# A change to a kernel

A Trainium2 kernel in Tile for eight cores. Each change is traced through the code before it is run; then its result is given, and at the end why.

## The inputs

From the reference program:

~~~python
kernel_name = 'mk_adaln_d1_jaxref_r8_dfd153'
~~~

The reference program's inputs, by name, type and shape, before any split over the cores:

~~~text
L0_attn_hidden_states: bfloat16 [2, 2048, 128]
L0_attn_Wq: bfloat16 [128, 128]
L0_attn_bq: bfloat16 [128]
L0_attn_Wk: bfloat16 [128, 128]
L0_attn_bk: bfloat16 [128]
L0_attn_Wv: bfloat16 [128, 128]
L0_attn_bv: bfloat16 [128]
L0_attn_Wo: bfloat16 [128, 128]
L0_attn_bo: bfloat16 [128]
L0_attn_Wtq: bfloat16 [2, 128]
L0_attn_btq: bfloat16 [2]
L0_attn_Wfq: bfloat16 [128, 2]
L0_attn_bfq: bfloat16 [128]
L0_ffn_router_w: bfloat16 [16, 128]
L0_ffn_bias: bfloat16 [16]
L0_ffn_gate_w: bfloat16 [16, 128, 128]
L0_ffn_up_w: bfloat16 [16, 128, 128]
L0_ffn_down_w: bfloat16 [16, 128, 128]
L0_ffn_sh_gate_w: bfloat16 [128, 256]
L0_ffn_sh_up_w: bfloat16 [128, 256]
L0_ffn_sh_down_w: bfloat16 [256, 128]
L0_c: bfloat16 [2, 128]
L0_wmod: bfloat16 [128, 768]
~~~

## The kernel

This version passes the check below.

~~~python
import numpy as np
import ml_dtypes
import concourse.bass as bass
import concourse.tile as tile
from concourse import mybir
F32 = mybir.dt.float32
BF = mybir.dt.bfloat16
FH = mybir.dt.float16
I32 = mybir.dt.int32
ALU = mybir.AluOpType
ACT = mybir.ActivationFunctionType
AX = mybir.AxisListType
P = 128
NTOK = 2048
CAUSAL = 2.0 ** 40
STEEP = 2.0 ** 60
WEDGE = 2.0 ** -12
L_MIN = 1.0e-28
L_MAX = 1.0e28
POOL_UNITS = (0, 2, 4)
ACT_UNITS = (7, 10, 12, 14, 16)
KEY_STEPS = {4: 2, 6: 3}
POOL_GROUPS = (1, 2, 3, 4, 5, 6, 7, 8)
def input_shard_spec():
    return {
        "L0_attn_hidden_states": ("core_a", None, None),
        "L0_c": ("core_a", None),
    }
def _const_masks():
    p = np.arange(P)
    diff = p[:, None] - p[None, :]
    incl = np.where(diff > 0, -0.5 * CAUSAL, 0.0)
    strict = np.where(diff >= 0, -0.5 * CAUSAL, 0.0)
    return np.concatenate([incl] * 4 + [strict] * 3, axis=1).astype(ml_dtypes.bfloat16)
def _const_sel():
    sel = np.zeros((P, 2, P), np.float32)
    for i in range(2):
        sel[[3 + i, 8 + i, 10 + i], i, :] = 1.0
    return sel.reshape(P, 2 * P).astype(ml_dtypes.bfloat16)
def _const_tri():
    tri = (np.arange(4)[:, None] > np.arange(4)[None, :]).astype(np.float32).reshape(1, 16)
    return np.repeat(tri * -1e-30, P, axis=0).astype(np.float32)
def kernel(tc, ins, outs):
    nc = tc.nc
    V, S, G, T, SY = nc.vector, nc.scalar, nc.gpsimd, nc.tensor, nc.sync
    out = outs[0]
    mk_dram = nc.inline_tensor(_const_masks(), name="cst_mk")
    sel_dram = nc.inline_tensor(_const_sel(), name="cst_sel")
    tri_dram = nc.inline_tensor(_const_tri(), name="cst_tri")
    with (
        tc.tile_pool(name="sb", bufs=1) as sb,
        tc.tile_pool(name="wk", bufs=2) as wk,
        tc.tile_pool(name="ps", bufs=1, space=bass.MemoryType.PSUM) as ps,
    ):
        def st(name, shape, dt=F32):
            return sb.tile(shape, dt, name=name)
        NB = {"S": 3, "D": 2, "c": 2, "m": 1}
        def pt(tag, shape=(P, 512), dt=F32):
            return ps.tile(list(shape), dt, tag=tag, name="ps_" + tag, bufs=NB[tag])
        x_sb = st("x_sb", [P, 4, 4, P], BF)
        xv = ins["L0_attn_hidden_states"][:].rearrange("b (s p r) d -> (b p) s r d", s=4, p=P)
        c_col = st("c_col", [P, 1], BF)
        wmod = st("wmod", [P, 6 * P], BF)
        tq = st("tq", [P, 2], BF)
        SY.dma_start(out=x_sb[:, 0], in_=xv[:, 0])
        SY.dma_start(out=c_col[:], in_=ins["L0_c"][:].rearrange("a d -> d a"))
        SY.dma_start(out=x_sb[:, 1], in_=xv[:, 1])
        SY.dma_start(out=wmod[:], in_=ins["L0_wmod"][:, :])
        SY.dma_start(out=x_sb[:, 2:4], in_=xv[:, 2:4])
        SY.dma_start(out=tq[:], in_=ins["L0_attn_Wtq"][:].rearrange("q d -> d q"))
        Wq = st("Wq", [P, P], BF)
        Wk = st("Wk", [P, P], BF)
        Wv = st("Wv", [P, P], BF)
        Wo = st("Wo", [P, P], BF)
        bcol = st("bcol", [P, 2], BF)
        SY.dma_start(out=Wq[:], in_=ins["L0_attn_Wq"][:, :])
        SY.dma_start(out=Wk[:], in_=ins["L0_attn_Wk"][:, :])
        SY.dma_start(out=Wo[:], in_=ins["L0_attn_Wo"][:, :])
        SY.dma_start(out=Wv[:], in_=ins["L0_attn_Wv"][:, :])
        sel = st("sel", [P, 2, P], BF)
        SY.dma_start(out=sel[:].rearrange("p k q -> p (k q)"), in_=sel_dram[:])
        SY.dma_start(out=bcol[:, 0:1], in_=ins["L0_attn_bq"][:].unsqueeze(1))
        rw = st("rw", [16, P], BF)
        SY.dma_start(out=rw[:], in_=ins["L0_ffn_router_w"][:, :])
        mtab = st("mtab", [P, 7, P], BF)
        SY.dma_start(out=mtab[:].rearrange("p k q -> p (k q)"), in_=mk_dram[:])
        btq = st("btq", [P, 2], BF)
        SY.dma_start(out=btq[:], in_=ins["L0_attn_btq"][:].partition_broadcast(P))
        SY.dma_start(out=bcol[:, 1:2], in_=ins["L0_attn_bv"][:].unsqueeze(1))
        wf_rows = st("wf_rows", [2, P], BF)
        SY.dma_start(out=wf_rows[:], in_=ins["L0_attn_Wfq"][:].rearrange("d q -> q d"))
        bofq = st("bofq", [P, 2, P], BF)
        SY.dma_start(out=bofq[:, 0, :], in_=ins["L0_attn_bo"][:].partition_broadcast(P))
        SY.dma_start(out=bofq[:, 1, :], in_=ins["L0_attn_bfq"][:].partition_broadcast(P))
        ebias = st("ebias", [P, 16], BF)
        SY.dma_start(out=ebias[:], in_=ins["L0_ffn_bias"][:].partition_broadcast(P))
        tri = st("tri", [P, 16])
        SY.dma_start(out=tri[:], in_=tri_dram[:])
        gw = st("gw", [P, 18, P], BF)
        uw = st("uw", [P, 18, P], BF)
        dw = st("dw", [P, 18, P], BF)
        SY.dma_start(out=gw[:, 16:18, :], in_=ins["L0_ffn_sh_gate_w"][:].rearrange("d (e f) -> d e f", e=2))
        SY.dma_start(out=uw[:, 16:18, :], in_=ins["L0_ffn_sh_up_w"][:].rearrange("d (e f) -> d e f", e=2))
        SY.dma_start(out=dw[:, 16:18, :], in_=ins["L0_ffn_sh_down_w"][:].rearrange("(e f) d -> f e d", e=2))
        SY.dma_start(out=gw[:, 0:16, :], in_=ins["L0_ffn_gate_w"][:].rearrange("e d f -> d e f"))
        SY.dma_start(out=uw[:, 0:16, :], in_=ins["L0_ffn_up_w"][:].rearrange("e d f -> d e f"))
        SY.dma_start(out=dw[:, 0:16, :], in_=ins["L0_ffn_down_w"][:].rearrange("e f d -> f e d"))
        order = {mybir.EngineType.PE, mybir.EngineType.Activation, mybir.EngineType.DVE, mybir.EngineType.Pool}
        manual = tc.manual_schedule(engines=order)
        manual.__enter__()
        cc = V.partition_id() % 4
        epsb = st("epsb", [P, 4])
        V.memset(epsb[:], 1e-5)
        eps1 = st("eps1", [P, 1])
        V.tensor_copy(out=eps1[:], in_=epsb[:, bass.ds(cc, 1)])
        ident_t = st("ident_t", [P, P], BF)
        ident = ident_t[:]
        G.memset(ident_t[:], 0.0)
        G.affine_select(out=ident_t[:], in_=ident_t[:], pattern=[[-1, P]], base=0, channel_multiplier=1,
                        compare_op=ALU.not_equal, fill=1.0)
        onesN = st("onesN", [P, P])
        G.memset(onesN[:], 1.0 / NTOK)
        ident_h = st("ident_h", [P, P], FH)
        G.tensor_copy(out=ident_h[:], in_=ident)
        fq = st("fq", [P, 4, 32], BF)
        G.memset(fq[:], 0.0)
        G.memset(fq[:, :, 14:16], 1.0)
        fk = st("fk", [P, 16, 32], BF)
        G.memset(fk[:], 0.0)
        G.memset(fk[:, :, 2:3], 1.0)
        G.memset(fk[:, :, 7:8], 1.0)
        half4 = st("half4", [P, 4])
        G.memset(half4[:], -0.5)
        xf = x_sb[:].rearrange("p s r d -> p (s r) d")
        z = st("z", [P, 16, P], FH)
        def z_slab(s):
            ts_ = slice(4 * s, 4 * s + 4)
            G.tensor_tensor(out=z[:, ts_], in0=xf[:, ts_],
                            in1=xf[:, ts_, P - 1:P].broadcast_to([P, 4, P]), op=ALU.subtract)
        def scale_slab(s):
            ts_ = slice(4 * s, 4 * s + 4)
            G.tensor_tensor(out=z[:, ts_], in0=z[:, ts_], in1=ms[:, ts_, 1:2].broadcast_to([P, 4, P]), op=ALU.mult)
            G.memset(z[:, ts_, P - 1:P], 1.0)
        z_slab(0)
        negI = st("negI", [P, P], BF)
        G.tensor_scalar(out=negI[:], in0=ident, scalar1=-1.0, scalar2=None, op0=ALU.mult)
        fqT = st("fqT", [P, 512], BF)
        G.memset(fqT[:], 0.0)
        fkT = st("fkT", [P, 4, 4, P], BF)
        G.memset(fkT[:], 0.0)
        S.preload_act_table_set("natural_log_exp_and_others")
        ce = st("ce", [P, 1])
        S.activation(out=ce[:], in_=c_col[:], func=ACT.Exp, scale=-1.0)
        bst = st("bst", [P, 16, 6])
        def stats(t0, t1):
            for t in range(t0, t1):
                V.bn_stats(out=bst[:, t], in_=xf[:, t])
        stats(0, 1)
        ce1 = st("ce1", [P, 1])
        V.tensor_scalar(out=ce1[:], in0=ce[:], scalar1=1.0, scalar2=None, op0=ALU.add)
        stats(1, 2)
        V.reciprocal(out=ce1[:], in_=ce1[:])
        stats(2, 3)
        cs = st("cs", [P, 1])
        V.tensor_tensor(out=cs[:], in0=ce1[:], in1=c_col[:], op=ALU.mult)
        stats(3, 4)
        cs2 = st("cs2", [P, 2], BF)
        V.tensor_copy(out=cs2[:, 0:1], in_=cs[:])
        stats(4, 5)
        V.tensor_tensor(out=cs2[:, 1:2], in0=cs[:], in1=cs2[:, 0:1], op=ALU.subtract)
        stats(5, 8)
        xT = st("xT", [P, 4, 4, P], BF)
        def transp(s):
            tp = pt("S" if s < 3 else "D", (P, 4, P), BF)
            for r in range(4):
                T.transpose(tp[:, r], x_sb[:, s, r], ident)
            return tp
        tps = [transp(0), transp(1)]
        modC = pt("m")
        for n, k in enumerate((1, 0, 3, 4)):
            for i in range(2):
                T.matmul(modC[:, n:n + 1], lhsT=wmod[:, k * P:(k + 1) * P], rhs=cs2[:, i:i + 1],
                         start=i == 0, stop=i == 1)
        S.copy(out=xT[:, 0], in_=tps[0][:])
        S.copy(out=xT[:, 1], in_=tps[1][:])
        S.preload_act_table_set("sqrt_and_others")
        mcol = st("mcol", [P, 4])
        V.tensor_copy(out=mcol[:], in_=modC[:, 0:4])
        sa_c = mcol[:, 1:2]
        sb_c = mcol[:, 2:3]
        stats(8, 9)
        ca1_c = st("ca1_c", [P, 1])
        V.tensor_scalar(out=ca1_c[:], in0=mcol[:, 0:1], scalar1=1.0, scalar2=None, op0=ALU.add)
        cb1_c = st("cb1_c", [P, 1])
        V.tensor_scalar(out=cb1_c[:], in0=mcol[:, 3:4], scalar1=1.0, scalar2=None, op0=ALU.add)
        w32 = st("w32", [P, 2])
        V.tensor_scalar(out=w32[:], in0=tq[:], scalar1=ca1_c[:], scalar2=None, op0=ALU.mult)
        tps += [transp(2)]
        mw = pt("m")
        T.matmul(mw[:, 0:2], lhsT=onesN[:], rhs=w32[:], start=True, stop=True)
        tps += [transp(3)]
        modA = pt("c")
        for i in range(2):
            T.matmul(modA[:, 0:384], lhsT=cs2[:, i:i + 1].broadcast_to([P, P]), rhs=wmod[:, 0:384], start=i == 0,
                     stop=False, skip_group_check=True)
            T.matmul(modA[:, 384:512], lhsT=cs2[:, i:i + 1].broadcast_to([P, P]), rhs=wmod[:, 640:768], start=False,
                     stop=i == 1, skip_group_check=True)
        dropM = st("dropM", [P, P])
        G.tensor_scalar(out=dropM[:], in0=ident, scalar1=-1.0 / P, scalar2=None, op0=ALU.add)
        G.memset(dropM[:, P - 1:P], 0.0)
        z_slab(1)
        Wq32 = st("Wq32", [P, P])
        G.tensor_copy(out=Wq32[:], in_=Wq[:])
        z_slab(2)
        ca1_r = st("ca1_r", [P, P])
        S.copy(out=xT[:, 2], in_=tps[2][:])
        S.copy(out=xT[:, 3], in_=tps[3][:])
        S.activation(out=ca1_r[:], in_=modA[:, P:2 * P], func=ACT.Identity, bias=1.0)
        mods = st("mods", [P, 4 * P])
        S.copy(out=mods[:], in_=modA[:])
        gab = st("gab", [P, 2, P])
        mod_g = mods[:, 2 * P:4 * P].rearrange("p (k d) -> p k d", k=2)
        stats(9, 11)
        whl = st("whl", [P, 2, 2], FH)
        V.scalar_tensor_tensor(out=w32[:], in0=mw[:, 0:2], scalar=-float(NTOK) / P, in1=w32[:], op0=ALU.mult,
                               op1=ALU.add)
        stats(11, 12)
        V.tensor_copy(out=whl[:, 0], in_=w32[:])
        stats(12, 13)
        V.tensor_tensor(out=whl[:, 1], in0=w32[:], in1=whl[:, 0], op=ALU.subtract)
        stats(13, 15)
        x_own = st("x_own", [P, 4, P], BF)
        V.tensor_copy(out=x_own[:].unsqueeze(2), in_=x_sb[:, :, bass.ds(cc, 1), :])
        stats(15, 16)
        mq = pt("D", (P, 16, 2, 2))
        for t in range(16):
            T.matmul(mq[:, t], lhsT=xT[:, t // 4, t % 4], rhs=whl[:], start=True, stop=True)
        tpo = pt("c", (P, P + 16), BF)
        T.transpose(tpo[:, 0:P], Wo[:], ident)
        T.transpose(tpo[:, P:P + 16], rw[:], ident[0:16, 0:16])
        WoT = st("WoT", [P, P], BF)
        rwT = st("rwT", [P, 16], BF)
        S.copy(out=WoT[:], in_=tpo[:, 0:P])
        S.activation(out=gab[:], in_=mod_g, func=ACT.Abs, scale=2.0)
        mB = pt("m")
        T.matmul(mB[:, 0:P], lhsT=Wv[:], rhs=WoT[:], start=True, stop=True)
        tq32 = st("tq32", [P, 2])
        G.tensor_copy(out=tq32[:], in_=tq[:])
        bq32 = st("bq32", [P, 1])
        G.tensor_copy(out=bq32[:], in_=bcol[:, 0:1])
        ms = st("ms", [P, 16, 2])
        dm = st("dm", [P, 16])
        vs = st("vs", [P, 16])
        sm = st("sm", [P, 16])
        V.tensor_tensor(out=dm[:], in0=bst[:, :, 1], in1=bst[:, :, 4], op=ALU.subtract)
        V.tensor_tensor(out=vs[:], in0=bst[:, :, 2], in1=bst[:, :, 5], op=ALU.add)
        V.scalar_tensor_tensor(out=dm[:], in0=dm[:], scalar=32.0, in1=dm[:], op0=ALU.mult, op1=ALU.mult)
        G.tensor_tensor(out=sm[:], in0=bst[:, :, 1], in1=bst[:, :, 4], op=ALU.add)
        V.tensor_tensor(out=vs[:], in0=vs[:], in1=dm[:], op=ALU.add)
        G.tensor_scalar(out=ms[:, :, 0], in0=sm[:], scalar1=0.5, scalar2=None, op0=ALU.mult)
        sd = st("sd", [P, 16])
        S.activation(out=sd[:], in_=vs[:], func=ACT.Sqrt, scale=1.0 / P, bias=eps1[:])
        mBs = st("mBs", [P, P])
        S.copy(out=mBs[:], in_=mB[:, 0:P])
        S.copy(out=rwT[:], in_=tpo[:, P:P + 16])
        S.preload_act_table_set("natural_log_exp_and_others")
        wks = st("wks", [P, P])
        wsum = st("wsum", [P, 1])
        mqs = st("mqs", [P, 16, 2])
        V.tensor_reduce(out=mqs[:], in_=mq[:].rearrange("p t i k -> p t k i"), axis=AX.X, op=ALU.add)
        V.scalar_tensor_tensor(out=wks[:], in0=ca1_r[:], scalar=float(P) ** -0.5, in1=Wk[:], op0=ALU.mult,
                               op1=ALU.mult, accum_out=wsum[:])
        V.reciprocal(out=ms[:, :, 1], in_=sd[:])
        qa = st("qa", [P, 16, 2])
        V.tensor_tensor(out=qa[:], in0=mqs[:], in1=ms[:, :, 1:2].broadcast_to([P, 16, 2]), op=ALU.mult)
        V.tensor_scalar(out=wsum[:], in0=wsum[:], scalar1=1.0 / P, scalar2=None, op0=ALU.mult)
        mm = pt("D", (P, 16, 2))
        T.matmul(mm[:], lhsT=onesN[:], rhs=qa[:], start=True, stop=True)
        V.tensor_scalar(out=wks[:], in0=wks[:], scalar1=wsum[:], scalar2=None, op0=ALU.subtract)
        mA = pt("m")
        T.matmul(mA[:, 0:P], lhsT=Wq32[:], rhs=wks[:], start=True, stop=True)
        gsg = st("gsg", [P, 2, P])
        V.tensor_scalar(out=gsg[:], in0=mod_g, scalar1=0.0, scalar2=-0.5, op0=ALU.is_ge, op1=ALU.add)
        lnh = st("lnh", [P, 16])
        t1 = st("t1", [P, P])
        t2 = st("t2", [P, P])
        mso = st("mso", [P, 4, 2])
        V.tensor_copy(out=mso[:].unsqueeze(2),
                      in_=ms[:].rearrange("p (s r) k -> p s r k", s=4)[:, :, bass.ds(cc, 1), :])
        mean = st("mean", [P, 2])
        V.tensor_reduce(out=mean[:], in_=mm[:].rearrange("p t k -> p k t"), axis=AX.X, op=ALU.add)
        nmr = st("nmr", [P, 4])
        G.tensor_tensor(out=nmr[:], in0=mso[:, :, 0], in1=mso[:, :, 1], op=ALU.mult)
        G.tensor_scalar(out=nmr[:], in0=nmr[:], scalar1=-1.0, scalar2=None, op0=ALU.mult)
        F = st("F", [P, 16, 5])
        m4 = st("m4", [P, 16, 4])
        V.tensor_tensor(out=F[:, :, 0:2], in0=qa[:], in1=mean[:].unsqueeze(1).broadcast_to([P, 16, 2]),
                        op=ALU.subtract)
        V.scalar_tensor_tensor(out=m4[:, :, 0:2], in0=F[:, :, 0:2], scalar=-0.5, in1=F[:, :, 0:2], op0=ALU.mult,
                               op1=ALU.mult)
        V.scalar_tensor_tensor(out=F[:, :, 3], in0=F[:, :, 0], scalar=-WEDGE, in1=F[:, :, 1], op0=ALU.mult,
                               op1=ALU.add)
        V.tensor_tensor(out=F[:, :, 2], in0=m4[:, :, 0], in1=m4[:, :, 1], op=ALU.add)
        V.scalar_tensor_tensor(out=F[:, :, 4], in0=F[:, :, 0], scalar=WEDGE, in1=F[:, :, 1], op0=ALU.mult,
                               op1=ALU.add)
        Fo = st("Fo", [P, 4, 5])
        V.tensor_copy(out=Fo[:].unsqueeze(2),
                      in_=F[:].rearrange("p (s r) k -> p s r k", s=4)[:, :, bass.ds(cc, 1), :])
        G.tensor_copy(out=fk[:, :, 0:2], in_=F[:, :, 0:2])
        G.tensor_copy(out=fk[:, :, 14:15], in_=F[:, :, 2:3])
        G.tensor_tensor(out=fk[:, :, 12:14], in0=F[:, :, 0:2], in1=fk[:, :, 0:2], op=ALU.subtract)
        G.tensor_copy(out=fk[:, :, 5:7], in_=F[:, :, 0:2])
        G.tensor_tensor(out=fk[:, :, 15:16], in0=F[:, :, 2:3], in1=fk[:, :, 14:15], op=ALU.subtract)
        fmid = st("fmid", [P, 4, 5])
        V.tensor_copy(out=fq[:, :, 0:5], in_=Fo[:])
        V.tensor_tensor(out=m4[:, :, 2], in0=F[:, :, 0], in1=F[:, :, 1], op=ALU.mult)
        V.tensor_tensor(out=fmid[:], in0=Fo[:], in1=fq[:, :, 0:5], op=ALU.subtract)
        V.tensor_copy(out=fq[:, :, 12:14], in_=Fo[:, :, 0:2])
        V.tensor_copy(out=fq[:, :, 5:10], in_=fmid[:])
        V.tensor_tensor(out=m4[:, :, 3], in0=F[:, :, 2], in1=F[:, :, 2], op=ALU.mult)
        V.tensor_tensor(out=fq[:, :, 10:12], in0=fmid[:, :, 3:5], in1=fq[:, :, 8:10], op=ALU.subtract)
        AT1 = st("AT1", [P, P])
        S.copy(out=AT1[:], in_=mA[:, 0:P])
        gab2 = st("gab2", [P, 2, P])
        ga_r = gab2[:, 0]
        gb_r = gab2[:, 1]
        V.scalar_tensor_tensor(out=gab2[:], in0=gab[:], scalar=0.5, in1=gsg[:], op0=ALU.max, op1=ALU.mult)
        xo = st("xo", [P, 4, P], FH)
        for s in range(4):
            S.activation(out=xo[:, s], in_=x_own[:, s], func=ACT.Identity, scale=mso[:, s, 1:2], bias=nmr[:, s:s + 1])
        AT = st("AT", [P, P], FH)
        S.activation(out=AT[:], in_=mA[:, 0:P], func=ACT.Copy, scale=ca1_c[:])
        n2 = float(NTOK) ** 2
        mg = pt("c")
        T.matmul(mg[:, 1:3], lhsT=sa_c.broadcast_to([P, P]), rhs=tq32[:], start=True, stop=True)
        T.matmul(mg[:, 0:1], lhsT=wks[:], rhs=bq32[:], start=True, stop=False)
        T.matmul(mg[:, 0:1], lhsT=AT1[:], rhs=sa_c, start=False, stop=True)
        g0 = st("g0", [P, 3])
        V.tensor_copy(out=g0[:], in_=mg[:, 0:3])
        scale_slab(0)
        cq = st("cq", [P, 2])
        G.tensor_tensor(out=cq[:], in0=g0[:, 1:3], in1=btq[:], op=ALU.add)
        G.tensor_tensor(out=cq[:], in0=cq[:], in1=mean[:], op=ALU.add)
        qo = st("qo", [P, 4, 2])
        G.tensor_tensor(out=qo[:], in0=Fo[:, :, 0:2], in1=cq[:].unsqueeze(1).broadcast_to([P, 4, 2]), op=ALU.add)
        qs = st("qs", [P, 4, 2])
        G.tensor_tensor(out=qs[:], in0=qo[:], in1=qo[:], op=ALU.mult)
        qn = st("qn", [P, 4])
        G.tensor_tensor(out=qn[:], in0=qs[:, :, 0], in1=qs[:, :, 1], op=ALU.add)
        G.tensor_scalar(out=qn[:], in0=qn[:], scalar1=1e-24, scalar2=None, op0=ALU.max)
        scale_slab(1)
        tpq = pt("D", (32, 512), BF)
        for s in range(4):
            T.transpose(tpq[:, P * s:P * s + P], fq[:, s], ident)
        m4p = pt("m", (P, 16, 4))
        T.matmul(m4p[:], lhsT=onesN[:], rhs=m4[:], start=True, stop=True)
        tpx = pt("S", (P, 4, P), FH)
        for s in range(4):
            T.transpose(tpx[:, s], xo[:, s], ident_h[:])
        cmask = st("cmask", [P, 4, P], BF)
        V.tensor_copy(out=cmask[:], in_=mtab[:, bass.ds(3 - cc, 4), :])
        V.tensor_copy(out=fqT[0:32], in_=tpq[:])
        e4 = st("e4", [P, 4])
        V.tensor_reduce(out=e4[:], in_=m4p[:].rearrange("p t k -> p k t"), axis=AX.X, op=ALU.add)
        xoT = st("xoT", [P, 4, P], FH)
        S.copy(out=xoT[:], in_=tpx[:])
        S.activation(out=lnh[:], in_=ms[:, :, 1], func=ACT.Ln)
        def broadcast(i):
            bp_ = pt("S")
            T.matmul(bp_[:], lhsT=sel[:, i], rhs=fqT[:], start=True, stop=True)
            return bp_
        def key_slab(s):
            tpk = pt("D", (32, 4, P), BF)
            for r in range(4):
                T.transpose(tpk[:, r], fk[:, 4 * s + r], ident)
            return tpk
        bps = [broadcast(0), broadcast(1)]
        tpk = key_slab(0)
        e1 = st("e1", [P, 1])
        V.tensor_tensor(out=e1[:], in0=e4[:, 0:1], in1=e4[:, 1:2], op=ALU.add)
        ed = st("ed", [P, 2])
        V.tensor_tensor(out=ed[:, 0:1], in0=e4[:, 0:1], in1=e4[:, 1:2], op=ALU.subtract)
        vv = st("vv", [P, 1])
        V.tensor_tensor(out=vv[:], in0=e4[:, 2:3], in1=e4[:, 2:3], op=ALU.mult)
        V.scalar_tensor_tensor(out=ed[:, 1:2], in0=ed[:, 0:1], scalar=ed[:, 0:1], in1=e4[:, 3:4], op0=ALU.mult,
                               op1=ALU.add)
        e2s = st("e2s", [P, 1])
        V.tensor_scalar(out=e2s[:], in0=e1[:], scalar1=4.0 * STEEP, scalar2=None, op0=ALU.mult)
        V.tensor_tensor(out=vv[:], in0=vv[:], in1=ed[:, 1:2], op=ALU.add)
        V.tensor_scalar(out=vv[:], in0=vv[:], scalar1=8.0 * n2 / (n2 - 1.0), scalar2=1e-30, op0=ALU.mult, op1=ALU.max)
        ab = st("ab", [P, 2, 512])
        S.copy(out=ab[:, 0], in_=bps[0][:])
        V.tensor_copy(out=fkT[0:32, 0], in_=tpk[:])
        mG = pt("S")
        T.matmul(mG[:], lhsT=AT[:], rhs=xoT[:].rearrange("p s i -> p (s i)"), start=True, stop=True)
        tpk = key_slab(1)
        S.copy(out=ab[:, 1], in_=bps[1][:])
        sdt = st("sdt", [P, 1])
        S.activation(out=sdt[:], in_=vv[:], func=ACT.Ln)
        S.activation(out=sdt[:], in_=sdt[:], func=ACT.Exp, scale=0.5)
        GT = st("GT", [P, 512], FH)
        S.activation(out=GT[:], in_=mG[:], func=ACT.Identity, bias=g0[:, 0:1])
        S.activation(out=qn[:], in_=qn[:], func=ACT.Ln)
        S.activation(out=qn[:], in_=qn[:], func=ACT.Exp, scale=-0.5)
        nthr = st("nthr", [P, 1])
        BT = st("BT", [P, P + 1])
        xc = st("xc", [P, 4, P])
        ebias2 = st("ebias2", [P, 2, 16])
        def output_side():
            yield
            V.scalar_tensor_tensor(out=nthr[:], in0=sdt[:], scalar=-1.25 * STEEP, in1=e2s[:], op0=ALU.mult,
                                   op1=ALU.add)
            V.tensor_copy(out=fkT[0:32, 1], in_=tpk[:])
            G.tensor_scalar(out=t2[:], in0=bofq[:, 1], scalar1=0.1, scalar2=None, op0=ALU.mult)
            G.tensor_tensor(out=t1[:], in0=mods[:, 0:P], in1=bofq[:, 0], op=ALU.add)
            G.tensor_tensor(out=t1[:], in0=t1[:], in1=t2[:], op=ALU.add)
            yield
            cps = pt("m")
            T.matmul(cps[:, 0:P], lhsT=bcol[:, 1:2].broadcast_to([P, P]), rhs=WoT[:], start=True, stop=False)
            T.matmul(cps[:, 0:P], lhsT=sa_c.broadcast_to([P, P]), rhs=mBs[:], start=False, stop=True)
            yield
            crow = st("crow", [P, P])
            V.tensor_tensor(out=crow[:], in0=cps[:, 0:P], in1=t1[:], op=ALU.add)
            BT1 = st("BT1", [P, P])
            V.scalar_tensor_tensor(out=BT1[:], in0=mBs[:], scalar=ca1_c[:], in1=ga_r, op0=ALU.mult, op1=ALU.mult)
            qr = st("qr", [P, 4, 2], BF)
            G.tensor_tensor(out=qr[:], in0=qo[:], in1=qn[:].unsqueeze(2).broadcast_to([P, 4, 2]), op=ALU.mult)
            G.tensor_tensor(out=crow[:], in0=crow[:], in1=ga_r, op=ALU.mult)
            wfr = st("wfr", [2, P], BF)
            V.scalar_tensor_tensor(out=wfr[:], in0=wf_rows[:], scalar=0.1, in1=gab2[0:2, 0], op0=ALU.mult, op1=ALU.mult)
            dg0 = st("dg0", [P, P])
            G.tensor_tensor(out=dg0[:], in0=ca1_r[:], in1=ga_r, op=ALU.mult)
            dg = st("dg", [P, P], FH)
            G.tensor_tensor(out=dg[:], in0=dg0[:], in1=ident, op=ALU.mult)
            yield
            mB2 = pt("m")
            T.matmul(mB2[:, 0:P], lhsT=dropM[:], rhs=BT1[:], start=True, stop=True)
            tpn = pt("c", (2, 4, P), BF)
            for s in range(4):
                T.transpose(tpn[:, s], qr[:, s], ident)
            yield
            S.copy(out=BT[:, 0:P], in_=mB2[:, 0:P])
            V.tensor_copy(out=BT[:, P:P + 1], in_=ident_t[:, P - 1:P])
            qrT = st("qrT", [2, 4, P], BF)
            S.copy(out=qrT[:], in_=tpn[:])
            z_slab(3)
            G.tensor_copy(out=z[:, 8:16, P - 1], in_=sd[:, 8:16])
            xw = st("xw", [P, 4, P])
            G.tensor_tensor(out=xw[:], in0=x_own[:], in1=crow[:].unsqueeze(1).broadcast_to([P, 4, P]), op=ALU.add)
            G.tensor_scalar(out=ebias2[:], in0=ebias[:].unsqueeze(1).broadcast_to([P, 2, 16]), scalar1=2.0, scalar2=None,
                            op0=ALU.mult)
            yield
            yield
            yield
            bp = pt("m", (P, 4, P))
            for s in range(4):
                T.matmul(bp[:, s], lhsT=xoT[:, s], rhs=dg[:], start=True, stop=False)
                T.matmul(bp[:, s], lhsT=qrT[:, s], rhs=wfr[:], start=False, stop=True)
            yield
            V.tensor_tensor(out=xc[:], in0=xw[:], in1=bp[:], op=ALU.add)
        def groups(h):
            g = []
            for s in range(2 * h + 2):
                if s <= 2 * h:
                    g += [(s, (0, 1), 0, 256), (s, (2, 3), 0, 256)]
                else:
                    g += [(s, (0, 1, 2, 3), P, P)]
            return g
        def scores(h, grp):
            s, rr, q0, w = grp
            n = len(rr)
            qs_ = slice(256 * h + q0, 256 * h + q0 + w)
            diag = s >= 2 * h
            dp = pt("D", (P, n, w))
            sp = pt("S", (P, n, w))
            for k, r in enumerate(rr):
                T.matmul(dp[:, k], lhsT=fkT[:, s, r], rhs=fqT[:, qs_], start=k == 0,
                         stop=(k == n - 1 and not diag), skip_group_check=True)
            for k, r in enumerate(rr):
                T.matmul(sp[:, k], lhsT=xT[:, s, r], rhs=GT[:, qs_], start=k == 0, stop=False, skip_group_check=True)
            if diag:
                T.matmul(dp[:, :, 0:P], lhsT=ident, rhs=cmask[:, rr[0]:rr[-1] + 1], start=False, stop=True,
                         skip_group_check=True)
            return dp, sp
        m1s = {}
        def ahead(i):
            h, (s, rr, q0, w) = seq[i]
            qs_ = slice(256 * h + q0, 256 * h + q0 + w)
            m1 = m1s[i] = wk.tile([P, len(rr), w], BF, tag="m1", name="m1", bufs=5)
            if i in POOL_GROUPS:
                for k in range(1, len(rr), 2):
                    G.tensor_scalar(out=m1[:, k], in0=ab[:, 0, qs_], scalar1=F[:, 4 * s + rr[k], 3:4], scalar2=STEEP,
                                    op0=ALU.is_gt, op1=ALU.mult)
        def wedge(i):
            h, (s, rr, q0, w) = seq[i]
            n = len(rr)
            qs_ = slice(256 * h + q0, 256 * h + q0 + w)
            m1 = m1s.pop(i)
            m2 = wk.tile([P, n, w], BF, tag="m2", name="m2", bufs=3)
            for k, r in enumerate(rr):
                if k % 2 == 0 or i not in POOL_GROUPS:
                    V.tensor_scalar(out=m1[:, k], in0=ab[:, 0, qs_], scalar1=F[:, 4 * s + r, 3:4], scalar2=STEEP,
                                    op0=ALU.is_gt, op1=ALU.mult)
            for k, r in enumerate(rr):
                V.scalar_tensor_tensor(out=m2[:, k], in0=ab[:, 1, qs_], scalar=F[:, 4 * s + r, 4:5], in1=m1[:, k],
                                       op0=ALU.is_lt, op1=ALU.mult)
            return m2
        def distance(grp, dp):
            s, rr, q0, w = grp
            rl_ = wk.tile([P, len(rr), w], BF, tag="rl", name="rl", bufs=3)
            S.activation(out=rl_[:], in_=dp[:], func=ACT.Relu, scale=-2.0 * STEEP, bias=nthr[:])
            return rl_
        def penal(sp, rl_, m2):
            T.matmul(sp[:], lhsT=negI[:], rhs=m2[:], start=False, stop=False, skip_group_check=True)
            T.matmul(sp[:], lhsT=negI[:], rhs=rl_[:], start=False, stop=True, skip_group_check=True)
        def weights(grp, sp):
            s, rr, q0, w = grp
            ex = wk.tile([P, len(rr), w], BF, tag="ex", name="ex", bufs=3)
            for k, r in enumerate(rr):
                t = 4 * s + r
                S.activation(out=ex[:, k], in_=sp[:, k], func=ACT.Exp, scale=ms[:, t, 1:2],
                             bias=lnh[:, t:t + 1] if s >= 2 else 0.0)
            return ex
        def values(grp, ex, ctx, first, last):
            s, rr, q0, w = grp
            for k, r in enumerate(rr):
                T.matmul(ctx[:, q0:256], lhsT=z[:, 4 * s + r], rhs=ex[:, k], start=first and k == 0,
                         stop=last and k == len(rr) - 1)
        ctxs = st("ctxs", [P, 2, 256])
        def advance(gen, n=1):
            for _ in range(n):
                if gen is not None:
                    next(gen, None)
        x1 = st("x1", [P, 4, P])
        lsum = st("lsum", [P, 4])
        h2T = st("h2T", [P, 512], FH)
        cmT = st("cmT", [16, 512], BF)
        cbc = st("cbc", [P, 2, 16, 256], BF)
        scr = nc.dram_tensor("cmb_scr", [2, 16, 256], BF)
        def post(h):
            sl = slice(2 * h, 2 * h + 2)
            cols = slice(256 * h, 256 * h + 256)
            def tt(name, shape, dt=F32):
                return wk.tile(shape, dt, name=name, tag=name, bufs=2)
            ap = pt("m", (P, 2, P + 1))
            for i in range(2):
                T.matmul(ap[:, i], lhsT=ctxs[:, h, P * i:P * i + P], rhs=BT[:], start=i == 0, stop=i == 1,
                         skip_group_check=True)
            yield
            rl = tt("rl2", [P, 2])
            V.reciprocal(out=rl[:], in_=ap[:, :, P])
            for i in range(2):
                V.scalar_tensor_tensor(out=x1[:, 2 * h + i], in0=ap[:, i, 0:P], scalar=rl[:, i:i + 1],
                                       in1=xc[:, 2 * h + i], op0=ALU.mult, op1=ALU.add)
            G.tensor_copy(out=lsum[:, sl], in_=rl[:])
            b2 = tt("b2", [P, 2, 6])
            mv2 = tt("mv2", [P, 2, 2])
            for i in range(2):
                V.bn_stats(out=b2[:, i], in_=x1[:, 2 * h + i])
            for i in range(2):
                V.bn_aggr(out=mv2[:, i], in_=b2[:, i])
            rs2 = tt("rs2", [P, 2])
            if h == 0:
                S.activation(out=rs2[:], in_=mv2[:, :, 1], func=ACT.Ln, bias=eps1[:])
                S.activation(out=rs2[:], in_=rs2[:], func=ACT.Exp, scale=-0.5)
            else:
                V.tensor_scalar(out=rs2[:], in0=mv2[:, :, 1], scalar1=1e-5, scalar2=None, op0=ALU.add)
                G.tensor_tensor(out=rs2[:], in0=rs2[:], in1=half4[:, 0:2], op=ALU.pow)
            yield
            xh2 = tt("xh2", [P, 2, P], FH)
            for i in range(2):
                V.tensor_scalar(out=xh2[:, i], in0=x1[:, 2 * h + i], scalar1=mv2[:, i, 0:1], scalar2=rs2[:, i:i + 1],
                                op0=ALU.subtract, op1=ALU.mult)
            yield
            tp2 = pt("m", (P, 2, P), FH)
            for i in range(2):
                T.transpose(tp2[:, i], xh2[:, i], ident_h[:])
            yield
            V.tensor_scalar(out=h2T[:, cols], in0=tp2[:].rearrange("p s i -> p (s i)"), scalar1=cb1_c[:],
                            scalar2=sb_c, op0=ALU.mult, op1=ALU.add)
            yield
            mr = pt("m", (P, 2, 16))
            for i in range(2):
                c0 = 256 * h + P * i
                T.matmul(mr[:, i], lhsT=h2T[:, c0:c0 + P], rhs=rwT[:], start=True, stop=True)
            yield
            sc = tt("sc", [P, 2, 16])
            ss = tt("ss", [P, 2, 16])
            if h == 0:
                S.activation(out=sc[:], in_=mr[:], func=ACT.Exp, scale=-1.0)
                V.tensor_scalar(out=sc[:], in0=sc[:], scalar1=1.0, scalar2=0.5, op0=ALU.add, op1=ALU.mult)
                V.reciprocal(out=sc[:], in_=sc[:])
                V.tensor_tensor(out=ss[:], in0=sc[:], in1=ebias2[:], op=ALU.add)
            else:
                S.activation(out=sc[:], in_=mr[:], func=ACT.Tanh, scale=0.5)
                V.scalar_tensor_tensor(out=ss[:], in0=sc[:], scalar=1.0, in1=ebias2[:], op0=ALU.add, op1=ALU.add)
            s2 = ss[:].rearrange("p s (q k) -> p (s q) k", k=2)
            hi = tt("hi", [P, 16])
            lo = tt("lo", [P, 16])
            V.tensor_tensor(out=hi[:], in0=s2[:, :, 0], in1=s2[:, :, 1], op=ALU.max)
            V.tensor_tensor(out=lo[:], in0=s2[:, :, 0], in1=s2[:, :, 1], op=ALU.min)
            yield
            h2v = hi[:].rearrange("p (g k) -> p g k", k=2)
            l2v = lo[:].rearrange("p (g k) -> p g k", k=2)
            gs = tt("gs", [P, 8])
            hs = tt("hs", [P, 8])
            V.tensor_tensor(out=hs[:], in0=h2v[:, :, 0], in1=h2v[:, :, 1], op=ALU.add)
            V.tensor_tensor(out=lo[:], in0=lo[:], in1=hi[:], op=ALU.add)
            if h:
                V.tensor_scalar(out=sc[:], in0=sc[:], scalar1=1.0, scalar2=None, op0=ALU.add)
            V.tensor_tensor(out=gs[:], in0=l2v[:, :, 0], in1=l2v[:, :, 1], op=ALU.max)
            V.tensor_scalar(out=ss[:], in0=ss[:], scalar1=2.0, scalar2=None, op0=ALU.add)
            V.tensor_tensor(out=gs[:], in0=gs[:], in1=hs[:], op=ALU.max)
            yield
            gv = gs[:].rearrange("p (s g) -> p s g", s=2)
            gt = tt("gt", [P, 2, 16])
            g4 = gt[:].rearrange("p s (a b) -> p s a b", a=4)
            V.tensor_tensor(out=g4, in0=gv.unsqueeze(2).broadcast_to([P, 2, 4, 4]),
                            in1=gv.unsqueeze(3).broadcast_to([P, 2, 4, 4]), op=ALU.subtract)
            V.tensor_tensor(out=gt[:], in0=gt[:], in1=tri[:].unsqueeze(1).broadcast_to([P, 2, 16]), op=ALU.is_gt)
            rk = tt("rk", [P, 8])
            V.tensor_reduce(out=rk[:], in_=gt[:].rearrange("p s (a b) -> p (s a) b", a=4), axis=AX.X, op=ALU.add)
            yield
            mk = tt("mk", [P, 2, 16])
            V.scalar_tensor_tensor(out=mk[:].rearrange("p s (g k) -> p (s g) k", k=4),
                                   in0=rk[:].unsqueeze(2).broadcast_to([P, 8, 4]), scalar=1.5,
                                   in1=ss[:].rearrange("p s (g k) -> p (s g) k", k=4), op0=ALU.is_lt, op1=ALU.mult)
            top = tops[h]
            for i in range(2):
                V.max(out=top[:, i], in_=mk[:, i])
            V.memset(top[:, :, 4:8], 3.0e38)
            yield
            mr2 = tt("mr2", [P, 2, 16])
            for i in range(2):
                V.match_replace(out=mr2[:, i], in_to_replace=top[:, i], in_values=mk[:, i], imm_value=-3.0e38)
            gsel = tt("gsel", [P, 2, 16])
            tw = tt("tw", [P, 2])
            for i in range(2):
                V.scalar_tensor_tensor(out=gsel[:, i], in0=mr2[:, i], scalar=-1.0e38, in1=sc[:, i], op0=ALU.is_lt,
                                       op1=ALU.mult, accum_out=tw[:, i:i + 1])
            V.tensor_scalar(out=tw[:], in0=tw[:], scalar1=2e-20, scalar2=None, op0=ALU.add)
            V.reciprocal(out=tw[:], in_=tw[:])
            cmb = tt("cmb", [P, 2, 16], BF)
            V.scalar_tensor_tensor(out=cmb[:], in0=gsel[:], scalar=2.5, in1=tw[:].unsqueeze(2).broadcast_to([P, 2, 16]),
                                   op0=ALU.mult, op1=ALU.mult)
            yield
            tpc = pt("m", (16, 2, P), BF)
            for i in range(2):
                T.transpose(tpc[:, i], cmb[:, i], ident)
            yield
            V.tensor_copy(out=cmT[:, cols], in_=tpc[:].rearrange("e s i -> e (s i)"))
            SY.dma_start(out=scr[h], in_=cmT[:, cols])
            for q in range(2):
                SY.dma_start(out=cbc[:, h, 8 * q:8 * q + 8, :].rearrange("p e t -> p (e t)"),
                             in_=scr[h, 8 * q:8 * q + 8, :].rearrange("e t -> (e t)").partition_broadcast(P))
        tops = [st("top%d" % q, [P, 2, 8]) for q in range(2)]
        mine = st("mine", [P, 4, P], BF)
        units = [(h, k) for h in range(2) for k in [8] + list(range(8))]
        hid = {}
        yps = {}
        ups = {}
        def up_half(n):
            h, k = units[n]
            tsl = slice(256 * h, 256 * h + 256)
            hp = pt("D", (P, 2, 256))
            up = pt("S", (P, 2, 256))
            for j in range(2):
                T.matmul(hp[:, j], lhsT=gw[:, 2 * k + j], rhs=h2T[:, tsl], start=True, stop=True)
            for j in range(2):
                T.matmul(up[:, j], lhsT=uw[:, 2 * k + j], rhs=h2T[:, tsl], start=True, stop=True)
            ups[n] = hp, up
        def gate(n):
            hp, up = ups.pop(n)
            sl_ = wk.tile([P, 2, 256], BF, tag="sl", name="sl", bufs=4)
            S.activation(out=sl_[:], in_=hp[:], func=ACT.Silu)
            g1 = wk.tile([P, 2, 256], BF, tag="g1", name="g1", bufs=12)
            if n in ACT_UNITS + POOL_UNITS:
                uc = wk.tile([P, 2, 256], BF, tag="uc", name="uc", bufs=4)
                S.copy(out=uc[:], in_=up[:])
                (G if n in POOL_UNITS else V).tensor_tensor(out=g1[:], in0=uc[:], in1=sl_[:], op=ALU.mult)
            else:
                V.tensor_tensor(out=g1[:], in0=up[:], in1=sl_[:], op=ALU.mult)
            hid[n] = g1
        pool_units = ((0, 1, 2, 3, 4, 5, 6), ())
        def combine(n):
            h, k = units[n]
            if k == 8:
                return
            g2 = wk.tile([P, 2, 256], BF, tag="g2", name="g2", bufs=6)
            E = G if k in pool_units[h] else V
            E.tensor_tensor(out=g2[:], in0=hid[n][:], in1=cbc[:, h, 2 * k:2 * k + 2, :], op=ALU.mult)
            hid[n] = g2
        def down(n):
            h, k = units[n]
            if k == 8:
                yps[h] = pt("c", (P, 2, P))
            yp = yps[h]
            g = hid.pop(n)
            for j in range(2):
                for i in range(2):
                    T.matmul(yp[:, i], lhsT=g[:, j, P * i:P * i + P], rhs=dw[:, 2 * k + j],
                             start=(k == 8 and j == 0 and i == 0), stop=(k == 7 and j == 1),
                             skip_group_check=True)
            if k == 7:
                yg = wk.tile([P, 2, P], F32, tag="yg", name="yg", bufs=2)
                V.tensor_tensor(out=yg[:], in0=yp[:], in1=gb_r.unsqueeze(1).broadcast_to([P, 2, P]), op=ALU.mult)
                V.tensor_tensor(out=mine[:, 2 * h:2 * h + 2], in0=yg[:], in1=x1[:, 2 * h:2 * h + 2], op=ALU.add)
        every = [st("every%d" % q, [P, 8, P], BF) for q in range(4)]
        ov = out.rearrange("a (s p c) d -> p a s c d", s=4, p=P)
        def exchange(h):
            ev = [every[2 * h], every[2 * h + 1]]
            with tc.collective(replica_groups=[list(range(8))], shared_outs=[e[:] for e in ev], sems=1) as col:
                (recv,) = col.sems
                inc = 0
                for i in range(2):
                    inc += col.remote_dma_broadcast_einops(ev[i][:], mine[:, 2 * h + i], remote_sem=recv,
                                                           repeat="R p d -> S p R d")
                col.wait_inc(recv, inc, acquire=[e[:] for e in ev])
            for i in range(2):
                for a in range(2):
                    SY.dma_start(out=ov[:, a, 2 * h + i], in_=ev[i][:, 4 * a:4 * a + 4])
        seq = [(0, g) for g in groups(0)] + [(1, g) for g in groups(1)]
        nA = len(groups(0))
        NG = len(seq)
        ctx, dps, sps, m2s, exs = {}, {}, {}, {}, {}
        posts = None
        side = None
        def attention_step(i):
            advance(side)
            if i < NG + 2:
                advance(posts)
            if i == 0:
                ahead(0)
                ahead(1)
            if i + 2 < NG:
                ahead(i + 2)
            if i in KEY_STEPS:
                tpk_ = key_slab(KEY_STEPS[i])
            if 0 <= i - 3 < NG:
                h, g = seq[i - 3]
                first = i - 3 in (0, nA)
                last = i - 3 in (nA - 1, NG - 1)
                if first:
                    ctx[h] = pt("c", (P, 256))
                values(g, exs.pop(i - 3), ctx[h], first, last)
            if i < NG:
                h, g = seq[i]
                dps[i], sps[i] = scores(h, g)
                m2s[i] = wedge(i)
            if i in KEY_STEPS:
                V.tensor_copy(out=fkT[0:32, KEY_STEPS[i]], in_=tpk_[:])
            advance(side)
            if 0 <= i - 1 < NG:
                rl_ = distance(seq[i - 1][1], dps.pop(i - 1))
                penal(sps[i - 1], rl_, m2s.pop(i - 1))
            if i < NG + 1:
                advance(posts)
            if 0 <= i - 2 < NG:
                exs[i - 2] = weights(seq[i - 2][1], sps.pop(i - 2))
            if i - 3 in (nA - 1, NG - 1):
                h = seq[i - 3][0]
                (V.tensor_copy if h else S.copy)(out=ctxs[:, h], in_=ctx[h][:])
        side = output_side()
        for i in range(NG + 3):
            if i == nA + 3:
                posts = post(0)
            attention_step(i)
            if i == NG + 1:
                S.preload_act_table_set("silu_and_others")
            if i > NG:
                up_half(i - NG - 1)
        advance(posts, 2)
        postb = post(1)
        advance(postb, 2)
        gate(0)
        gate(1)
        lag = 8
        before = {4: 1, 5: 1, 12: 1}
        after = {2: 1, 3: 1, 4: 1, 5: 1, 6: 2, 7: 1, 8: 1, 12: 1}
        for n in range(2, 18 + lag):
            if n < 18:
                up_half(n)
                advance(postb, before.get(n, 0))
                gate(n)
            advance(postb, after.get(n, 0))
            if 0 <= n - 6 < 9:
                combine(n - 6)
            if 0 <= n - lag < 9:
                down(n - lag)
            if n - lag == 8:
                exchange(0)
            if n > 16 and n - 8 < 18:
                combine(n - 8)
                down(n - 8)
        manual.__exit__(None, None, None)
        exchange(1)
~~~

## The check

Each version is built for the chip and then run in the instruction-level simulator with its race detector on. The run must end, and the outputs must be finite and agree with the reference within bounds. A version can fail by a data race, a semaphore race, a deadlock, NaN or inf, wrong values, a read of memory that it has not written, or a refusal by the build. The simulator fills memory that was never written with NaN and refuses most reads of bytes that still belong to an earlier tile. Tile gives a tile its slot at its first write; tiles of one tag take their slots in the order in which the code first writes them, while other ready work may be reordered; a deadlock over slots is found when the kernel is built. The race detector takes semaphore waits and drains, with what follows from them, as order. Queue order serves between TensorE's matmuls and transposes, except in the row-tile case below; on another engine it does not order a compute instruction's write after an earlier compute instruction's read, whatever the distance. It also counts as data races, when nothing orders them, two engines on one PSUM bank and 32-partition quadrant, reads included; two matmuls from different row tiles of one tiling mode into one bank and quadrant; and two Pool instructions in which different Q7 cores both read or both write the same 16 partitions, the cores being counted from each operand's start partition. A wait on an engine's compute instruction covers its earlier compute instructions. Most reads of SBUF or PSUM bytes last written under another tensor's name are refused, padding included.

## Change 1, to the kernel above

~~~diff
--- before.py
+++ after.py
@@ -414,48 +414,48 @@
             G.tensor_scalar(out=t2[:], in0=bofq[:, 1], scalar1=0.1, scalar2=None, op0=ALU.mult)
             G.tensor_tensor(out=t1[:], in0=mods[:, 0:P], in1=bofq[:, 0], op=ALU.add)
             G.tensor_tensor(out=t1[:], in0=t1[:], in1=t2[:], op=ALU.add)
+            BT1 = st("BT1", [P, P])
+            V.scalar_tensor_tensor(out=BT1[:], in0=mBs[:], scalar=ca1_c[:], in1=ga_r, op0=ALU.mult, op1=ALU.mult)
             yield
             cps = pt("m")
             T.matmul(cps[:, 0:P], lhsT=bcol[:, 1:2].broadcast_to([P, P]), rhs=WoT[:], start=True, stop=False)
             T.matmul(cps[:, 0:P], lhsT=sa_c.broadcast_to([P, P]), rhs=mBs[:], start=False, stop=True)
-            yield
-            crow = st("crow", [P, P])
-            V.tensor_tensor(out=crow[:], in0=cps[:, 0:P], in1=t1[:], op=ALU.add)
-            BT1 = st("BT1", [P, P])
-            V.scalar_tensor_tensor(out=BT1[:], in0=mBs[:], scalar=ca1_c[:], in1=ga_r, op0=ALU.mult, op1=ALU.mult)
+            T.matmul(cps[:, P:2 * P], lhsT=dropM[:], rhs=BT1[:], start=True, stop=True)
+            yield
             qr = st("qr", [P, 4, 2], BF)
             G.tensor_tensor(out=qr[:], in0=qo[:], in1=qn[:].unsqueeze(2).broadcast_to([P, 4, 2]), op=ALU.mult)
-            G.tensor_tensor(out=crow[:], in0=crow[:], in1=ga_r, op=ALU.mult)
-            wfr = st("wfr", [2, P], BF)
-            V.scalar_tensor_tensor(out=wfr[:], in0=wf_rows[:], scalar=0.1, in1=gab2[0:2, 0], op0=ALU.mult, op1=ALU.mult)
             dg0 = st("dg0", [P, P])
             G.tensor_tensor(out=dg0[:], in0=ca1_r[:], in1=ga_r, op=ALU.mult)
             dg = st("dg", [P, P], FH)
             G.tensor_tensor(out=dg[:], in0=dg0[:], in1=ident, op=ALU.mult)
             yield
-            mB2 = pt("m")
-            T.matmul(mB2[:, 0:P], lhsT=dropM[:], rhs=BT1[:], start=True, stop=True)
+            yield
+            crow = st("crow", [P, P])
+            V.tensor_tensor(out=crow[:], in0=cps[:, 0:P], in1=t1[:], op=ALU.add)
+            V.tensor_copy(out=BT[:, 0:P], in_=cps[:, P:2 * P])
+            V.tensor_copy(out=BT[:, P:P + 1], in_=ident_t[:, P - 1:P])
+            wfr = st("wfr", [2, P], BF)
+            V.scalar_tensor_tensor(out=wfr[:], in0=wf_rows[:], scalar=0.1, in1=gab2[0:2, 0], op0=ALU.mult, op1=ALU.mult)
+            G.tensor_tensor(out=crow[:], in0=crow[:], in1=ga_r, op=ALU.mult)
+            yield
             tpn = pt("c", (2, 4, P), BF)
             for s in range(4):
                 T.transpose(tpn[:, s], qr[:, s], ident)
-            yield
-            S.copy(out=BT[:, 0:P], in_=mB2[:, 0:P])
-            V.tensor_copy(out=BT[:, P:P + 1], in_=ident_t[:, P - 1:P])
+            xw = st("xw", [P, 4, P])
+            G.tensor_tensor(out=xw[:], in0=x_own[:], in1=crow[:].unsqueeze(1).broadcast_to([P, 4, P]), op=ALU.add)
+            z_slab(3)
+            G.tensor_copy(out=z[:, 8:16, P - 1], in_=sd[:, 8:16])
+            G.tensor_scalar(out=ebias2[:], in0=ebias[:].unsqueeze(1).broadcast_to([P, 2, 16]), scalar1=2.0, scalar2=None,
+                            op0=ALU.mult)
+            yield
             qrT = st("qrT", [2, 4, P], BF)
             S.copy(out=qrT[:], in_=tpn[:])
-            z_slab(3)
-            G.tensor_copy(out=z[:, 8:16, P - 1], in_=sd[:, 8:16])
-            xw = st("xw", [P, 4, P])
-            G.tensor_tensor(out=xw[:], in0=x_own[:], in1=crow[:].unsqueeze(1).broadcast_to([P, 4, P]), op=ALU.add)
-            G.tensor_scalar(out=ebias2[:], in0=ebias[:].unsqueeze(1).broadcast_to([P, 2, 16]), scalar1=2.0, scalar2=None,
-                            op0=ALU.mult)
-            yield
-            yield
             yield
             bp = pt("m", (P, 4, P))
             for s in range(4):
                 T.matmul(bp[:, s], lhsT=xoT[:, s], rhs=dg[:], start=True, stop=False)
                 T.matmul(bp[:, s], lhsT=qrT[:, s], rhs=wfr[:], start=False, stop=True)
+            yield
             yield
             V.tensor_tensor(out=xc[:], in0=xw[:], in1=bp[:], op=ALU.add)
         def groups(h):
@@ -560,12 +560,9 @@
             for i in range(2):
                 V.bn_aggr(out=mv2[:, i], in_=b2[:, i])
             rs2 = tt("rs2", [P, 2])
-            if h == 0:
-                S.activation(out=rs2[:], in_=mv2[:, :, 1], func=ACT.Ln, bias=eps1[:])
-                S.activation(out=rs2[:], in_=rs2[:], func=ACT.Exp, scale=-0.5)
-            else:
-                V.tensor_scalar(out=rs2[:], in0=mv2[:, :, 1], scalar1=1e-5, scalar2=None, op0=ALU.add)
-                G.tensor_tensor(out=rs2[:], in0=rs2[:], in1=half4[:, 0:2], op=ALU.pow)
+            V.tensor_scalar(out=rs2[:], in0=mv2[:, :, 1], scalar1=1e-5, scalar2=None, op0=ALU.add)
+            G.tensor_tensor(out=rs2[:], in0=rs2[:], in1=half4[:, 0:2], op=ALU.pow)
+            yield
             yield
             xh2 = tt("xh2", [P, 2, P], FH)
             for i in range(2):
@@ -588,18 +585,19 @@
             ss = tt("ss", [P, 2, 16])
             if h == 0:
                 S.activation(out=sc[:], in_=mr[:], func=ACT.Exp, scale=-1.0)
+                yield
                 V.tensor_scalar(out=sc[:], in0=sc[:], scalar1=1.0, scalar2=0.5, op0=ALU.add, op1=ALU.mult)
                 V.reciprocal(out=sc[:], in_=sc[:])
                 V.tensor_tensor(out=ss[:], in0=sc[:], in1=ebias2[:], op=ALU.add)
             else:
                 S.activation(out=sc[:], in_=mr[:], func=ACT.Tanh, scale=0.5)
+                yield
                 V.scalar_tensor_tensor(out=ss[:], in0=sc[:], scalar=1.0, in1=ebias2[:], op0=ALU.add, op1=ALU.add)
             s2 = ss[:].rearrange("p s (q k) -> p (s q) k", k=2)
             hi = tt("hi", [P, 16])
             lo = tt("lo", [P, 16])
             V.tensor_tensor(out=hi[:], in0=s2[:, :, 0], in1=s2[:, :, 1], op=ALU.max)
             V.tensor_tensor(out=lo[:], in0=s2[:, :, 0], in1=s2[:, :, 1], op=ALU.min)
-            yield
             h2v = hi[:].rearrange("p (g k) -> p g k", k=2)
             l2v = lo[:].rearrange("p (g k) -> p g k", k=2)
             gs = tt("gs", [P, 8])
@@ -771,16 +769,18 @@
                 up_half(i - NG - 1)
         advance(posts, 2)
         postb = post(1)
-        advance(postb, 2)
+        advance(postb, 3)
         gate(0)
         gate(1)
         lag = 8
-        before = {4: 1, 5: 1, 12: 1}
-        after = {2: 1, 3: 1, 4: 1, 5: 1, 6: 2, 7: 1, 8: 1, 12: 1}
+        before = {4: 1, 5: 1, 13: 1}
+        after = {2: 1, 3: 0, 4: 1, 5: 1, 6: 1, 7: 1, 8: 1, 13: 1}
         for n in range(2, 18 + lag):
             if n < 18:
                 up_half(n)
                 advance(postb, before.get(n, 0))
+                if n == 5:
+                    advance(postb)
                 gate(n)
             advance(postb, after.get(n, 0))
             if 0 <= n - 6 < 9:
~~~

### Trace

1. The diff, hunk by hunk.
 - `output_side`: BT1 moves to segment 2. The dropM matmul moves from its own `pt("m")` tile to `cps[:, P:2 * P]`. The crow and wfr work moves later, `S.copy` of BT becomes `V.tensor_copy`, z_slab(3), xw, ebias2 and tpn (tag "c") move, and yields shift.
 - `post`, rs2: both halves now use V add and G pow, with one extra yield.
 - `post`, sc: a yield is added after the activation in each branch, and the yield after `lo` is removed.
 - Tail: `advance(postb, 3)`, new `before` and `after`, and one extra `advance(postb)` at n == 5.

2. `output_side` timing. Two advances run per attention step. Segment 1 (empty) and segment 2 (BT1) run in i=0, segment 3 (cps) and 4 (qr, dg) in i=1, 5 (empty) and 6 (crow, BT, wfr) in i=2, 7 (tpn, xw, z) and 8 (qrT) in i=3, 9 (bp) and 10 (empty) in i=4, and 11 (xc) in i=5. The generator ends there.

3. Does the third matmul into the cps bank harm the first group? `T.matmul(cps[:, P:2 * P], ..., start=True, stop=True)` clears the has_written bits of the whole 2 KiB bank. The Trainium skill's page on PSUM says that only bits are cleared, not data. The cps group on columns 0:128 already ended with `stop=True`, and nothing accumulates there later. Its sum survives until V reads it. Columns 128:256 in fp32 are bytes 512 to 1023, inside one bank.

4. Operands of the moved work. BT1 reads mBs (ScalarE), ca1_c and gab2 (VectorE), all written before the loop. The matmul reads it one step later, and Tile adds the semaphore. BT is now copied PSUM to SBUF by V in fp32, which VectorE may do. The `crow` multiply on G touches SBUF only. xw follows it in segment 7.

5. PSUM tags. For "m" (one buffer), the order is m4p, cps, bp, ap. cps has its last reads by V in i=2 and bp is first written in i=4. xc reads bp in i=5 and ap comes in i=6, so no slot wait points backwards. For "c" (two buffers), tpn is first written at the top of i=3, ahead of ctx[0] in the same step. It takes the slot that tpo left, and ctx[0] takes that of mg, read into g0 long before. Closed by `S.copy(out=qrT[:], in_=tpn[:])` in i=3.

6. Late z and bias. z_slab(3) and the sd column for tiles 8 to 15 are written in i=3. `groups(0)` has 2 + 1 = 3 entries and `groups(1)` has 2·3 + 1 = 7, so nA=3 and NG=10. The first group with s=2 is seq[7], whose values run at i=10. wfr (i=2), qrT (i=3) and dg (i=1) all precede bp in i=4. xc (i=5) precedes post(0), which starts at i = nA+3 = 6.

7. rs2 for h=0. `half4[:, 0:2]` was set by `G.memset(half4[:], -0.5)`, and (var + 1e-5)^-0.5 equals the former exp of -0.5 ln. The form was already used for h=1.

8. Segments of `post` after the change, by call:
 1 ap; 2 x1 through rs2; 3 empty; 4 xh2; 5 tp2; 6 h2T; 7 mr; 8 activation into sc; 9 ss, hi, lo, hs, gs; 10 gt, rk; 11 mk, top; 12 mr2 through cmb; 13 tpc; 14 cmT copy, `SY.dma_start(out=scr[h], ...)` and the two loads of cbc.
 That is 13 yields, so 14 calls. Before, there were 12 yields and 13 calls: two were added and one removed.

9. Does post(1) get 14 calls? `advance(postb, 3)` gives 3. n=2 brings it to 4, n=3 adds none, n=4 reaches 6, n=5 gives before 7, extra 8, after 9. n=6 gives 10, n=7 gives 11, n=8 gives 12. n=13 gives 13 before and 14 after. post(1) therefore completes at n=13. combine first reads `cbc[:, 1]` only through the `n - 8` path, from n=18 (unit 10), so its data is issued first.

10. Does post(0) get 14 calls? `if i < NG + 2: advance(posts)` runs for i=6..11, which is 6 calls. `if i < NG + 1: advance(posts)` runs for i=6..10, which is 5 calls. The loop `range(NG + 3)` ends at i=12 with no call there. `advance(posts, 2)` adds 2. The total is 13, unchanged by the diff and exactly the old need. No later line advances `posts`; every later call names `postb`.

11. Consequence. Call 13 runs `T.transpose(tpc[:, i], cmb[:, i], ident)` and stops at the yield. Segment 14 of post(0) is never emitted. There is no copy to `cmT[:, 0:256]`, no DMA to `scr[0]` and no load of `cbc[:, 0]`. The only writer of cbc left is post(1), which writes `cbc[:, 1, ...]`.

12. Who reads the missing bytes? For n=6, `combine(0)` has k=8 and returns. For n=7, `combine(1)` has h=0, k=0, and G executes `in1=cbc[:, h, 2 * k:2 * k + 2, :]` on `cbc[:, 0, 0:2]`. That read has no write before it. cbc is an `st` tile whose first write anywhere now comes at n=13, so at n=7 the whole tile is unwritten. combine(2) to combine(8) read the rest of half 0.

13. Could another line supply the half? `cbc` appears only in its declaration, in the DMA inside `post` and in `combine`. The h index of the DMA is the argument of `post`, so half 0 depends on post(0) alone. The suspicion stands.

14. The remaining tail. The h=0 FFN up matmuls at i=11 read `h2T[:, 0:256]`, written by call 6 in i=8. That is sound. The tpc tile of post(0) has no reader, and the next "m" tile, ap of post(1), can take its bank after those transposes on the same PE queue. No deadlock follows from this.

15. Weighing. The PSUM merge and the moves in `output_side` hold. The fault is the call count: 14 are needed and 13 given, so the h=0 combine weights never reach cbc. It is certain on every schedule. It should first appear as the read of unwritten cbc in combine(1), before any NaN spreads to the output. A builder complaint about a tile read before its first write would be the same fault seen earlier. The forecast is a read of never-written memory.

Verdict before the run: it reads memory that it has not written, or goes out of bounds (chance of passing: 3 in 100).

### Result

The version read memory that it had not written, or went out of bounds.

~~~text
concourse.bass_interp.WorkerFailure: Worker process crashed during simulation: 1 (exit code 1), 2 (exit code 1), 3 (exit code 1), 4 (exit code 1), 5 (exit code 1), 6 (exit code 1), 7 (exit code 1), 8 (exit code 1)
Worker 1 raised RuntimeError: Attempt to read data for sbuf tensor cbc_472 (id: 108) accessed memory that's uninitialized
(The other workers' errors are in this exception's `raised`, and on stderr.)
~~~

## Trying a fix

Steps 10 to 12 of the trace found this fault: the uninitialized sbuf tensor cbc_472 of the message is `cbc`, whose half 0 needs call 14 of `post(0)`, while 13 are made. One more call must precede `post(1)`; raising `advance(posts, 2)` supplies it and keeps every yield.

~~~diff
--- before.py
+++ after.py
@@ -768,5 +768,5 @@
             if i > NG:
                 up_half(i - NG - 1)
-        advance(posts, 2)
+        advance(posts, 3)
         postb = post(1)
         advance(postb, 3)
~~~

The loop gives 6 + 5 calls and the patch 3, so all 14 segments of `post(0)` run, with the `cbc[:, 0]` loads issued before `combine(1)` at n=7. The copy out of `tpc` precedes the next "m" tile, `ap` of `post(1)`, so no slot wait points backwards. `post(1)` keeps its 14 calls. What remains is a race or a value error in the moved `output_side` work that the crash may have hidden; none shows in the code. Chance of passing: 90 in 100.

The patched version passed the check.

The run confirms that one more call of `post(0)` cures the fault; the patched version was not run on a chip. No order beyond the lost segment is added, and the change stays whole. Calls 12 to 14 now stand back to back after the loop, so no attention step lies between them. The first guard, widened from `if i < NG + 2:` to `NG + 3`, would also bring the total to 14 calls, with one more call at i=12; that was not run.

## Why change 1 failed

A generator driven by counted `next` calls emits only the segments that it is called for. `next(gen, None)` hides a surplus of calls, and a shortfall raises nothing with any form of `next`. A run with 13 yields needs 14 calls, the last of them for the code after the last yield. Before the change both halves needed 13, and post(0) got exactly 13, with no slack.

On a chip (not run), the code leaves half 0's expert weights as whatever bytes SBUF holds, so the output would be wrong.

The trace in hindsight. Steps 8, 10 and 11 decided it, and step 12 named the unwritten half; all four hold. The result closes the doubt in step 15: the build accepts the version and the simulator stops on cbc. That `combine(1)` is the reader is likely, not printed. The patched version keeps the merged `cps` bank and the moved `output_side` work and passes, which supports steps 3 to 6. It also keeps post(1)'s schedule, in line with step 9.

To carry over. When a change adds or removes yields in a generator driven by counted advances, recount the segments against the calls for every instance separately, since here post(1)'s schedule was retuned and post(0)'s was not. Check above all who emits the last segment's writes.
